# Conditioned attention and SwiGLU layer, then GELU-gated quantised feed-forward layer

A Trainium2 kernel in raw Bass, and a series of changes to it. Each change is traced through the code, then its result is given.

The kernel runs two layers over B batches, with queues for SP, Pool, ACT, DVE and PE inside one Block. The first layer is a software pipeline: `timeline` places every compute stage by a `T_` step, a step modulo 32 gives its position `z`, and three successive batches are in flight at once. The second layer repeats the idea per row tile with `tiles_at`. The Q and K projections are split into high, middle and low bf16 parts, stored to DRAM and reloaded as stacked rows for the score matmuls. Only semaphores order the engines: `need(eng, name, per, b, k)` waits for `b * per + k` counts, so `per` must equal the increments that one batch makes.

## The inputs

The reference program's inputs, by name, type and shape:

~~~text
x: float32 [8, 512, 256]
cond_256: float32 [8, 64]
L0_cond_attn_gamma_w: float32 [256, 64]
L0_cond_attn_beta_w: float32 [256, 64]
L0_cond_W_q: float32 [256, 256]
L0_cond_W_k: float32 [256, 256]
L0_cond_W_v: float32 [256, 256]
L0_cond_W_o: float32 [256, 256]
L0_cond_attn_alpha_w: float32 [256, 64]
L0_cond_ffn_gamma_w: float32 [256, 64]
L0_cond_ffn_beta_w: float32 [256, 64]
L0_cond_gate_w: float32 [1024, 256]
L0_cond_hidden_w: float32 [1024, 256]
L0_cond_out_w: float32 [256, 1024]
L0_cond_out_b: float32 [256]
L0_cond_ffn_alpha_w: float32 [256, 64]
L1_cond_norm_w: float32 [256, 64]
L1_cond_up_w: float32 [2048, 256]
L1_cond_down_w: float32 [256, 1024]
~~~

## The kernel

This version passes the check below. Parts that the changes do not touch are left out, as marked.

~~~python
from contextlib import ExitStack
import concourse.bass as bass
from concourse import mybir
F32 = mybir.dt.float32
F32R = mybir.dt.float32r
F16 = mybir.dt.float16
BF16 = mybir.dt.bfloat16
ALU = mybir.AluOpType
ACT = mybir.ActivationFunctionType
AX_X = mybir.AxisListType.X
P = 128
EPS = 1e-6
QUANT_EPS = 1e-5
ROUND = 12582912.0
P_SHIFT = 6.931471805599453
def build(nc, x, cond, w, out):
    B, S, D = x.shape
    C = cond.shape[1]
    F = w["gate_w"].shape[0]
    H = 16
    DH = D // H
    SCALE = (H / D) ** 0.5
    KD = D // P
    KF = F // P
    TT = S // P
    HT = P // DH
    NPART = 3
    KROWS = 6 * DH
    VW = NPART * DH + 1
    Q_PARTS = (0, 1, 2, 0, 1, 0)
    K_PARTS = (0, 0, 0, 1, 1, 2)
    NCH = 2 * KF
    HALF = S // 2
    STEPS = 2 * H
    T_SQ1, T_XN1, T_XT1, T_H1, T_HH1, T_HL1 = 1, 2, 3, 4, 5, 5
    T_QK, T_V = (7, 8, 10, 11), (12, 13)
    T_MAX = 18
    GROUP = 4
    T_TURN = [T_MAX + 2 * GROUP * (g + 1) for g in range(H // GROUP)]
    T_ST = T_MAX + 11
    T_PV = T_ST + 3
    T_OT = T_PV + STEPS + 1
    T_OP = (T_OT + 3, T_OT + 4)
    T_SQ2, T_XN2, T_XT2, T_H2, T_HH2, T_HL2 = [T_OT + n for n in (6, 7, 8, 9, 10, 10)]
    T_GH = [T_OT + 13 + n - (n > 5) for n in range(NCH)]
    T_DOWN = [t + 2 for t in T_GH]
    T_BIAS = T_OT + 17
    assert T_DOWN[-1] + 1 < 3 * STEPS
    NP_BUF = 4
    ON_DVE = [6, 8, 10, 12, 14, 24]
    N_DVE = len(ON_DVE)
    N_POOL = STEPS - N_DVE
    KINDS = ("attn_gamma_w", "attn_beta_w", "ffn_gamma_w", "ffn_beta_w", "norm_w", "attn_alpha_w", "ffn_alpha_w")
    NSC = 5
    with ExitStack() as ctx:
        def sb(name, shape, dt=F32):
            return ctx.enter_context(nc.sbuf_tensor(name, shape, dt))
        def ps(name, shape, dt=F32):
            return ctx.enter_context(nc.psum_tensor(name, shape, dt))
        def sem(name):
            return ctx.enter_context(nc.semaphore(name))
        parts_d = nc.dram_tensor("parts_d", (B, 2, NPART, D, S), BF16).ap()
        v_d = nc.dram_tensor("v_d", (B, P, TT, H, VW), BF16).ap()
        shift_d = nc.dram_tensor("shift_d", (B, NPART, H * TT, P), BF16).ap()
        alpha_d = nc.dram_tensor("alpha_d", (B, 3 * D), F32).ap()
        x2_d = nc.dram_tensor("x2_d", (B, S, D), F32).ap()
# ... lines 67 to 136 left out
        core = ps("core", [P, 4, 512])
        smb = [core[:, n, :] for n in range(2)]
        stb = [core[:, 2 + n, :] for n in range(2)]
        core_flat = core[:, :, :].rearrange("p a b -> p (a b)")
        pvb = ps("pvb", [P, 512])
        gen = [ps(f"gen{i}", [P, 512]) for i in range(3)]
        xt_bank = gen[0][:, 0:KD * P]
        down_bank = gen[1][:, 0:D]
        qt_bank = pvb[:, :].bitcast(BF16)
        XT_BANK, QK_BANK, V_BANK, OT_BANK, OP_BANK = (2, 0), (0, 1, 1, 2), (0, 2), (0, 1), (1, 2)
        Y_BANK = 2
        wbank = gen + [pvb]
        names = """past raw_load raw_up_load raw_down_load cond_load ob_load ident_set consts_set cond_t cond_tc cw_t cw_tc
        tab_mm tab_copy row_mm row_copy row_ob alpha_stored kones
        wt_t wt_hi wt_lo cur_set cur2_set
        xa_load xr_load al_load sq1 ms1 rs1 xn1 xt1 h32_1 hh1 hl1
        qk_mm qk_h qk_r qk_m qk_l v_mm v_h v_r v_m v_l parts0_st parts1_st v_st stack0_ld stack1_ld v0_ld v1_ld
        smax_mm smax shift_t shift_c shift_st shift_ld
        st_mm exp_ ph_ pl_pool pl_dve pv_mm o_sum o_rec o_norm
        o_t oh ol oproj xt_ x1_ x1b sq2 ms2 rs2 xn2 xt2 h32_2 hh2 hl2
        gh_mm tanh_ u_ a_ ah a_lo y_mm yt x2_ x2_st
        wsum wsum_mm wq_ tern tern_t_ tern_c up_t up_hi up_lo
        x2_ld0 x2_ld1 x2_ld2 x2_ld3 xr_ld0 xr_ld1 xr_ld2 xr_ld3 out_st0 out_st1 out_st2 out_st3
        sq3 ms3 rs3 xn3 xt3 h32_3 hh3 hl3 g_mm v2_mm gelu hmul amax qscale q32_ qi_ q_t q_tc d_mm final
        """.split()
        s = {n: sem(n) for n in names}
        def need(eng, name, per, b, k):
            v = b * per + k
            if isinstance(v, int) and (v <= 0 or b >= B):
                return
            eng.wait_ge(s[name], v)
        def past(eng, b):
            if not isinstance(b, int):
                eng.sem_inc(s["past"], 1)
        def need_low(eng, b, m):
            n = sum(k <= m % STEPS for k in ON_DVE)
            if m % STEPS in ON_DVE:
                need(eng, "pl_dve", N_DVE, b + m // STEPS, n)
            else:
                need(eng, "pl_pool", N_POOL, b + m // STEPS, m % STEPS + 1 - n)
        def run_pipeline(eng, iteration):
            for i in (-1, 0, 1):
                iteration(i, i >= 1, i >= 0, True)
            with eng.Fori(2, B - 1) as i:
                iteration(i, True, True, True)
            for i in (B - 1, B):
                iteration(i, True, i < B, False)
        def timeline(i, prev, here, prep):
            there = (prep, here, prev)
            def at(z, t):
                return [i + 1 - t // STEPS] if t % STEPS == z and there[t // STEPS] else []
            def stream(z, t0):
                third = next(n for n in range(3) if t0 <= z + n * STEPS < t0 + STEPS)
                return [(i + 1 - third, z + third * STEPS - t0)] if there[third] else []
            return at, stream
        L_SQ3, L_XN3, L_XT3, L_H3, L_HH3 = -3, -2, -2, -1, -1
        L_Q, L_QT, L_DOWN = 0, 1, 2
        def tiles_at(i, prev, here, nxt):
            def at(z, lag):
                n = (z - lag) // TT
                return [(i + n, (z - lag) % TT)] if (here, nxt, prev)[n] else []
            return at
        def groups(raw, rows, kchunks, dst):
            tiles = [(r, k) for k in range(kchunks) for r in range(rows)]
            return [([raw(r, k) for r, k in tiles[4 * g:4 * g + 4]],
                     [t[:, :, :].rearrange("p k n -> p (k n)")[:, 512 * g:512 * g + 512] for t in dst])
                    for g in range(len(tiles) // 4)]
        def cols(raw):
            return lambda r, k: raw[:, r, k * P:(k + 1) * P]
        WG = (groups(cols(raw_qkvo), 3 * KD, KD, wqkv)
# ... lines 207 to 209 left out
        WG_UP = groups(cols(raw_up), 2 * KF, KD, wup)
        block = ctx.enter_context(nc.Block())
        def rows_of(t, b):
            return t[bass.ds(b, 1), :, :].rearrange("o (t p) d -> p (o t) d", p=P)
        @block.sync
        def _(sp):
            def need_sp(name, per, b, k):
                need(sp, name, per, b, k)
                past(sp, b)
            sp.dma_start(condr[:, :], cond).then_inc(s["cond_load"], 16)
            for i, n in enumerate(KINDS):
                sp.dma_start(cw[:, i, :, :], w[n].rearrange("(k p) c -> p k c", p=P)).then_inc(s["cond_load"], 16)
            sp.dma_start(obrow[:, :], w["out_b"].rearrange("(o d) -> o d", o=1).broadcast_to([B, D])).then_inc(s["ob_load"], 16)
            for i, n in enumerate(("W_q", "W_k", "W_v", "W_o")):
                sp.dma_start(raw_qkvo[:, KD * i:KD * i + KD, :], w[n].rearrange("(r p) i -> p r i", p=P)).then_inc(s["raw_load"], 16)
            for i, n in enumerate(("gate_w", "hidden_w")):
                sp.dma_start(raw_gh[:, KF * i:KF * i + KF, :], w[n].rearrange("(r p) i -> p r i", p=P)).then_inc(s["raw_load"], 16)
            sp.dma_start(raw_out, w["out_w"].rearrange("(r p) i -> p r i", p=P)).then_inc(s["raw_load"], 16)
            sp.wait_ge(s["row_ob"], 1)
            sp.dma_start(alpha_d, arow[:, :]).then_inc(s["alpha_stored"], 16)
            sp.wait_ge(s["alpha_stored"], 16)
            def stack(b, tile):
                for n in range(2):
                    need_sp(f"parts{n}_st", 16 * KD, b, 16 * (tile + 1))
                need_sp("st_mm", 2 * STEPS, b - 1, HT * 4 * (tile + 1))
                for st, which, parts in ((qst, 0, Q_PARTS), (kst, 1, K_PARTS)):
                    for g, part in enumerate(parts):
                        sp.dma_start(st[g * DH:(g + 1) * DH, tile * HT:(tile + 1) * HT, :],
                                     parts_d[bass.ds(b, 1), which, part, tile * P:(tile + 1) * P, :].rearrange("o (h d) t -> d (o h) t", d=DH)).then_inc(s[f"stack{tile}_ld"], 16)
            def v_load(b, tile):
                need_sp("v_st", 16, b, 16)
                need_sp("pv_mm", STEPS, b - 1, HT * 2 * (tile + 1))
                h0 = tile * HT
                sp.dma_start(vst[:, :, h0:h0 + HT, :],
                             v_d[bass.ds(b, 1), :, :, h0:h0 + HT, :].rearrange("o p t h w -> p (o t) (h w)")).then_inc(s[f"v{tile}_ld"], 16)
# ... lines 245 to 252 left out
            def store_parts(b, j):
                need_sp("qk_l", 2 * KD, b, j + 1)
                sp.dma_start(parts_d[bass.ds(b, 1), j % 2, :, (j // 2) * P:(j // 2 + 1) * P, :].rearrange("o n p t -> p (o n) t"),
                             qk3[:, j % 2, :, :]).then_inc(s[f"parts{j % 2}_st"], 16)
            def store_x2(b):
                need_sp("x2_", 2, b, 2)
                sp.dma_start(rows_of(x2_d, b), x1[:, :, :]).then_inc(s["x2_st"], 16)
            def iteration(i, prev, here, prep):
                last, nxt = i - 1, i + 1
                if not here and prev:
                    sp.wait_ge(s["st_mm"], 2 * STEPS * B)
                    sp.dma_start(raw_down.rearrange("p (r i) -> p r i", i=F), w["down_w"].rearrange("(r p) i -> p r i", p=P)).then_inc(s["raw_down_load"], 16)
                    sp.dma_start(raw_up, w["up_w"].rearrange("(r p) i -> p r i", p=P)).then_inc(s["raw_up_load"], 16)
                if prep:
                    need_sp("sq1", TT, nxt, 0)
                    need_sp("xn1", TT, nxt, 0)
                    sp.dma_start(xa[:, :, :], rows_of(x, nxt)).then_inc(s["xa_load"], 16)
                if not isinstance(i, int) or i >= 2:
                    store_x2(i - 2)
# ... lines 272 to 280 left out
                if prep:
                    store_parts(nxt, 0)
                    store_parts(nxt, 1)
                if here:
                    shift(i, 2)
                if prep:
                    store_parts(nxt, 2)
                    store_parts(nxt, 3)
                    if isinstance(i, int) and i == -1:
                        sp.wait_ge(s["wt_hi"], len(WG))
                        sp.wait_ge(s["wt_lo"], len(WG))
                    stack(nxt, 0)
                    need_sp("v_l", TT // 2, nxt, TT // 2)
                    sp.dma_start(v_d[bass.ds(nxt, 1), :, :, :, :].rearrange("o p t h w -> p (o t h w)"), v3[:, :, :, :]).then_inc(s["v_st"], 16)
                    v_load(nxt, 0)
                if here:
                    shift(i, 3)
                if prep:
                    shift(nxt, 0)
                    stack(nxt, 1)
                if prev and not here:
                    store_x2(last)
            run_pipeline(sp, iteration)
            sp.wait_ge(s["x2_st"], 16 * B)
            def tile_of(t, b, n):
                return t[bass.ds(b, 1), n * P:(n + 1) * P, :].rearrange("o p d -> p (o d)")
# ... lines 307 to 322 left out
        def _(pool):
            pool.memset(ident[:, :], 0.0).then_inc(s["ident_set"], 1)
            pool.memset(ident_bf[:, :], 0.0).then_inc(s["ident_set"], 1)
            pool.wait_ge(s["ident_set"], 2)
            for m in (ident, ident_bf):
                pool.affine_select(out=m[:, :], in_=m[:, :], compare_op=ALU.not_equal, fill=1.0, base=0,
                                   pattern=[[-1, P]], channel_multiplier=1).then_inc(s["ident_set"], 1)
            pool.memset(ones[:, :], 1.0).then_inc(s["consts_set"], 1)
            pool.memset(half_pow[:, :], -0.5).then_inc(s["consts_set"], 1)
            pool.memset(v3[:, :, :, VW - 1:VW], 1.0).then_inc(s["consts_set"], 1)
            pool.wait_ge(s["consts_set"], 3)
            pool.wait_ge(s["wt_lo"], len(WG))
            pool.memset(kst[KROWS:KROWS + NPART, :, :], 1.0).then_inc(s["kones"], 1)
            pool.wait_ge(s["kones"], 1)
            def rstd(b, i):
                need(pool, f"sq{i}", TT, b, TT)
                past(pool, b)
                st = stat[:, i % 2]
                pool.tensor_scalar(st[:, 1, :], st[:, 0, :], 1.0 / D, EPS, ALU.mult, ALU.add).then_inc(s[f"ms{i}"], 1)
                need(pool, f"ms{i}", 1, b, 1)
                pool.tensor_tensor(st[:, 2, :], st[:, 1, :], half_pow[:, :], ALU.pow).then_inc(s[f"rs{i}"], 1)
            def h_lo(b, i, h):
                for k in range(KD):
                    need(pool, f"hh{i}", KD, b, k + 1)
                    pool.tensor_tensor(h[1][:, k, :], h32[:, k, :], h[0][:, k, :].bitcast(F32), ALU.subtract).then_inc(s[f"hl{i}"], 1)
            def low(b, m):
                need(pool, "ph_", STEPS, b, m + 1)
                need(pool, "pv_mm", STEPS, b, m + 1 - NP_BUF)
                pool.tensor_tensor(pl[:, m % NP_BUF, :], p32[:, m % NP_BUF, :], ph[:, m % NP_BUF, :], ALU.subtract).then_inc(s["pl_pool"], 1)
            def qk_parts(b, j):
                need(pool, "qk_m", 2 * KD, b, j + 1)
                pool.tensor_tensor(qk3[:, j % 2, 2, :], rest[j], qk3[:, j % 2, 1, :], ALU.subtract).then_inc(s["qk_l"], 1)
            def v_parts(b, j):
                need(pool, "v_m", TT // 2, b, j + 1)
                res = rest[2 + j].rearrange("p (t h d) -> p t h d", t=2, h=H)
                pool.tensor_tensor(v3[:, 2 * j:2 * j + 2, :, 2 * DH:3 * DH], res, v3[:, 2 * j:2 * j + 2, :, DH:2 * DH], ALU.subtract).then_inc(s["v_l"], 1)
            def bias(b):
                need(pool, "xn2", TT, b, TT)
                need(pool, "al_load", 16, b, 16)
                pool.tensor_tensor(x1[:, :, :], x1[:, :, :], al[:, 2 * D:3 * D].unsqueeze(1).broadcast_to([P, TT, D]), ALU.add).then_inc(s["x1b"], 1)
            def a_low(b, n):
                need(pool, "ah", NCH, b, n + 1)
                need(pool, "y_mm", NCH, b, n - 1)
                pool.tensor_tensor(a2[1][:, n % 2, :], a32[:, n % 2, :], a2[0][:, n % 2, :].bitcast(F32), ALU.subtract).then_inc(s["a_lo"], 1)
            def iteration(i, *there):
                at, stream = timeline(i, *there)
                for z in range(STEPS):
                    for b in at(z, T_SQ1):
                        rstd(b, 1)
                    for b in at(z, T_SQ2):
                        rstd(b, 2)
                    for n, t in enumerate(T_GH):
                        for b in at(z, t + 2):
                            a_low(b, n)
                    for b in at(z, T_HL1):
                        h_lo(b, 1, hp)
                    for b in at(z, T_HL2):
                        h_lo(b, 2, hs)
                    for j, t in enumerate(T_QK):
                        for b in at(z, t + 2):
                            qk_parts(b, j)
                    for j, t in enumerate(T_V):
# ... lines 385 to 392 left out
            def rstd_b(b, t):
                need(pool, "sq3", TT, b, t + 1)
                past(pool, b)
                pool.tensor_scalar(stat[:, 0, 1, t:t + 1], stat[:, 0, 0, t:t + 1], 1.0 / D, EPS, ALU.mult, ALU.add).then_inc(s["ms3"], 1)
                need(pool, "ms3", TT, b, t + 1)
                pool.tensor_tensor(stat[:, 0, 2, t:t + 1], stat[:, 0, 1, t:t + 1], half_pow[:, 0:1], ALU.pow).then_inc(s["rs3"], 1)
            def h_lo_b(b, t):
                need(pool, "hh3", TT, b, t + 1)
                a = slice(t * P, (t + 1) * P)
                pool.tensor_tensor(hs[1][:, :, a], h32[:, :, a], hs[0][:, :, a].bitcast(F32), ALU.subtract).then_inc(s["hl3"], 1)
            def integers(b, t):
                need(pool, "q32_", TT, b, t + 1)
                need(pool, "q_t", TT, b, t - 1)
                past(pool, b)
                pool.tensor_scalar(qi[t % 2], q32[t % 2], -ROUND, 1.0, ALU.add, ALU.mult).then_inc(s["qi_"], 1)
            def iteration_b(i, *there):
                at = tiles_at(i, *there)
# ... lines 410 to 418 left out
        def _(act):
            def split_hi(gs, t_sem, hi_sem, lo_sem):
                for g, (_, dst) in enumerate(gs):
                    act.wait_ge(s[t_sem], g + 1)
                    act.copy(dst[0], wbank[g % 4][:, :]).then_inc(s[hi_sem], 1)
            split_hi(WG, "wt_t", "wt_hi", "wt_lo")
            def squares(b, i, src):
                for t in range(TT):
                    act.activation(xn[:, t, :], src[:, t, :], ACT.Square, accum_out=stat[:, i % 2, 0, t:t + 1]).then_inc(s[f"sq{i}"], 1)
            def h_hi(b, i, h):
                for k in range(KD):
                    need(act, f"h32_{i}", KD, b, k + 1)
                    act.copy(h[0][:, k, :], h32[:, k, :]).then_inc(s[f"hh{i}"], 1)
            def exp(b, m):
                for k in range(2):
                    need(act, "st_mm", 2 * STEPS, b, 2 * m + k + 1)
                    if k == 0:
                        need_low(act, b, m - NP_BUF)
                    act.activation(p32[:, m % NP_BUF, k * S:(k + 1) * S], stb[k], ACT.Exp, scale=SCALE).then_inc(s["exp_"], 1)
            def high(b, m):
                need(act, "exp_", 2 * STEPS, b, 2 * m + 2)
                need(act, "pv_mm", STEPS, b, m + 1 - NP_BUF)
                act.copy(ph[:, m % NP_BUF, :], p32[:, m % NP_BUF, :]).then_inc(s["ph_"], 1)
            def tanh(b, n):
                need(act, "gh_mm", NCH, b, n + 1)
                if n == 0:
                    need(act, "qk_l", 2 * KD, b + 2, 2)
                need(act, "u_", NCH, b, n - 1)
                act.activation(th[:, n % 2, :], gen[n % 2][:, 0:HALF], ACT.Tanh, scale=0.5).then_inc(s["tanh_"], 1)
            def a_high(b, n):
                need(act, "a_", NCH, b, n + 1)
                need(act, "y_mm", NCH, b, n - 1)
                act.copy(a2[0][:, n % 2, :], a32[:, n % 2, :]).then_inc(s["ah"], 1)
            def qk_high(b, j):
                need(act, "qk_mm", 2 * KD, b, j + 1)
                need(act, f"parts{j % 2}_st", 16 * KD, b, 16 * (j // 2))
                act.copy(qk3[:, j % 2, 0, :], gen[QK_BANK[j]][:, :]).then_inc(s["qk_h"], 1)
            def v_high(b, j):
                need(act, "v_mm", TT // 2, b, j + 1)
                need(act, "v_st", 16, b, 0)
                act.copy(v3[:, 2 * j:2 * j + 2, :, 0:DH], gen[V_BANK[j]][:, :].rearrange("p (t h d) -> p t h d", t=2, h=H)).then_inc(s["v_h"], 1)
            def qk_middle(b, j):
                need(act, "qk_r", 2 * KD, b, j + 1)
                act.copy(qk3[:, j % 2, 1, :], rest[j]).then_inc(s["qk_m"], 1)
            def v_middle(b, j):
                need(act, "v_r", TT // 2, b, j + 1)
                act.copy(v3[:, 2 * j:2 * j + 2, :, DH:2 * DH], rest[2 + j].rearrange("p (t h d) -> p t h d", t=2, h=H)).then_inc(s["v_m"], 1)
            def o_high(b):
                need(act, "gh_mm", NCH, b, 0)
                for k in range(KD):
                    need(act, "o_t", KD, b, k + 1)
                    act.copy(hs[0][:, k, :], gen[OT_BANK[k]][:, :]).then_inc(s["oh"], 1)
            def iteration(i, *there):
                at, stream = timeline(i, *there)
                for z in range(STEPS):
                    for j, t in enumerate(T_QK):
                        for b in at(z, t + 1):
                            qk_high(b, j)
                    for j, t in enumerate(T_V):
                        for b in at(z, t + 1):
                            v_high(b, j)
                    for b in at(z, T_OT + 1):
                        o_high(b)
                    for n, t in enumerate(T_GH):
                        for b in at(z, t + 1):
                            tanh(b, n)
                        for b in at(z, t + 2):
                            a_high(b, n)
                    for b, m in stream(z, T_ST):
                        exp(b, m)
                    for j, t in enumerate(T_QK):
                        for b in at(z, t + 2):
                            qk_middle(b, j)
                    for j, t in enumerate(T_V):
                        for b in at(z, t + 2):
                            v_middle(b, j)
                    for b in at(z, T_SQ1):
                        need(act, "xa_load", 16, b, 16)
                        need(act, "v_l", TT // 2, b, 0)
                        need(act, "xt2", KD, b - 3, KD)
                        squares(b, 1, xa)
                    for b in at(z, T_HH1):
                        need(act, "v_mm", TT // 2, b, 0)
                        h_hi(b, 1, hp)
                    for b in at(z, T_SQ2):
                        need(act, "x1_", 2, b, 2)
                        need(act, "xt1", KD, b + 2, KD)
                        squares(b, 2, x1)
                    for b in at(z, T_HH2):
                        h_hi(b, 2, hs)
                    for b, m in stream(z, T_ST + 1):
# ... lines 510 to 512 left out
            def iteration_b(i, *there):
                at = tiles_at(i, *there)
                for z in range(TT):
                    for b, t in at(z, L_HH3):
                        need(act, "h32_3", KD * TT, b, KD * (t + 1))
                        need(act, "v2_mm", 2 * TT, b, 2 * (t + 1 - TT))
                        a = slice(t * P, (t + 1) * P)
                        act.copy(hs[0][:, :, a], h32[:, :, a]).then_inc(s["hh3"], 1)
                    for b, t in at(z, L_SQ3):
                        need(act, f"x2_ld{t}", 16, b, 16)
# ... lines 523 to 531 left out
        def _(dve):
            dve.wait_ge(s["cond_t"], 1)
            dve.tensor_copy(condT[:, :], gen[0][0:C, 0:B]).then_inc(s["cond_tc"], 1)
            dve.wait_ge(s["cw_t"], 1)
            n_cwT = len(KINDS) * D
            dve.tensor_copy(p32_flat[0:C, n_cw:n_cw + n_cwT], core_flat[0:C, 0:n_cwT]).then_inc(s["cw_tc"], 1)
            dve.wait_ge(s["tab_mm"], 1)
            nt = NSC * KD
            dve.tensor_copy(table[:, 0:nt - KD, :].rearrange("p n b -> p (n b)"), gen[1][:, 0:(nt - KD) * B]).then_inc(s["tab_copy"], 1)
            dve.tensor_scalar(table[:, nt - KD:nt, :].rearrange("p n b -> p (n b)"), gen[1][:, (nt - KD) * B:nt * B], 1.0, None, ALU.add).then_inc(s["tab_copy"], 1)
            dve.wait_ge(s["row_mm"], 1)
            dve.tensor_copy(arow[:, 0:2 * D], pvb[0:B, :]).then_inc(s["row_copy"], 1)
            dve.wait_ge(s["row_copy"], 1)
            dve.wait_ge(s["ob_load"], 16)
            dve.tensor_tensor(arow[:, 2 * D:3 * D], arow[:, D:2 * D], obrow[:, :], ALU.mult).then_inc(s["row_ob"], 1)
            def split_lo(gs, hi_sem, lo_sem):
                for g, (_, dst) in enumerate(gs):
                    dve.wait_ge(s[hi_sem], g + 1)
                    dve.tensor_tensor(dst[1], wbank[g % 4][:, :], dst[0].bitcast(F32), ALU.subtract).then_inc(s[lo_sem], 1)
            split_lo(WG, "wt_hi", "wt_lo")
            dve.wait_ge(s["tab_copy"], 2)
            def xnorm(b, i, src):
                need(dve, f"rs{i}", 1, b, 1)
                for t in range(TT):
                    dve.tensor_scalar(xn[:, t, :], src[:, t, :], stat[:, i % 2, 2, t:t + 1], None, ALU.mult).then_inc(s[f"xn{i}"], 1)
            def affine(b, i, gamma, beta, c):
                for k in range(KD):
# ... lines 559 to 565 left out
            def tiles(t):
                return t.rearrange("p (t d) -> p t d", t=2)
            def scaled(name, to, src, col):
                dve.tensor_tensor(tiles(to), tiles(src[:, :]),
                                  al[:, col:col + D].unsqueeze(1).broadcast_to([P, 2, D]), ALU.mult).then_inc(s[name], 1)
            def maxima(b, n):
                need(dve, "smax_mm", 2 * STEPS, b, n + 1)
                dve.tensor_reduce(negmax[:, n // TT, n % TT:n % TT + 1], smb[n % 2], AX_X, ALU.max, negate=True).then_inc(s["smax"], 1)
            def shift_parts(b, g):
                ng = H // GROUP
                need(dve, "shift_t", ng, b, g + 1)
                dve.tensor_scalar(shift32[:, 0, :], smb[0][0:GROUP * TT, 0:P], P_SHIFT / SCALE, None, ALU.add).then_inc(s["shift_c"], 1)
                need(dve, "shift_st", 16 * ng, b, 16 * g)
                need(dve, "shift_c", 5 * ng, b, 5 * g + 1)
                dve.tensor_copy(shift3[:, 0, :], shift32[:, 0, :]).then_inc(s["shift_c"], 1)
                need(dve, "shift_c", 5 * ng, b, 5 * g + 2)
                dve.tensor_tensor(shift32[:, 1, :], shift32[:, 0, :], shift3[:, 0, :], ALU.subtract).then_inc(s["shift_c"], 1)
                need(dve, "shift_c", 5 * ng, b, 5 * g + 3)
                dve.tensor_copy(shift3[:, 1, :], shift32[:, 1, :]).then_inc(s["shift_c"], 1)
                need(dve, "shift_c", 5 * ng, b, 5 * g + 4)
                dve.tensor_tensor(shift3[:, 2, :], shift32[:, 1, :], shift3[:, 1, :], ALU.subtract).then_inc(s["shift_c"], 1)
            def low(b, m):
                need(dve, "ph_", STEPS, b, m + 1)
                need(dve, "pv_mm", STEPS, b, m + 1 - NP_BUF)
                dve.tensor_tensor(pl[:, m % NP_BUF, :], p32[:, m % NP_BUF, :], ph[:, m % NP_BUF, :], ALU.subtract).then_inc(s["pl_dve"], 1)
            def heads_out(b, r):
# ... lines 592 to 601 left out
                for k in range(2):
                    h = 2 * r + k
                    dve.tensor_tensor(o[:, :, h * DH:(h + 1) * DH], osum[:, k * TT:(k + 1) * TT, :],
                                      orec[:, k * TT:(k + 1) * TT].unsqueeze(2).broadcast_to([P, TT, DH]), ALU.mult).then_inc(s["o_norm"], 1)
            def qk_rest(b, j):
                need(dve, "qk_h", 2 * KD, b, j + 1)
                dve.tensor_tensor(rest[j], gen[QK_BANK[j]][:, :], qk3[:, j % 2, 0, :], ALU.subtract).then_inc(s["qk_r"], 1)
            def v_rest(b, j):
                need(dve, "v_h", TT // 2, b, j + 1)
                need(dve, "qk_l", 2 * KD, b, 3 + j)
                dve.tensor_tensor(rest[2 + j].rearrange("p (t h d) -> p t h d", t=2, h=H),
                                  gen[V_BANK[j]][:, :].rearrange("p (t h d) -> p t h d", t=2, h=H),
                                  v3[:, 2 * j:2 * j + 2, :, 0:DH], ALU.subtract).then_inc(s["v_r"], 1)
            def o_low(b):
                for k in range(KD):
                    need(dve, "oh", KD, b, k + 1)
                    dve.tensor_tensor(hs[1][:, k, :], gen[OT_BANK[k]][:, :], hs[0][:, k, :].bitcast(F32), ALU.subtract).then_inc(s["ol"], 1)
            def first_residual(b, c):
                if c == 0:
# ... lines 621 to 626 left out
                need(dve, "xt_", 2, b, c + 1)
                dve.tensor_tensor(x1[:, 2 * c:2 * c + 2, :], tiles(xt[c]), xr[:, 2 * c:2 * c + 2, :], ALU.add).then_inc(s["x1_"], 1)
            def swiglu(b, n):
                need(dve, "tanh_", NCH, b, n + 1)
                dve.scalar_tensor_tensor(out=ug[:, n % 2, :], in0=th[:, n % 2, :], scalar=1.0,
                                         in1=gen[n % 2][:, 0:HALF], op0=ALU.add, op1=ALU.mult).then_inc(s["u_"], 1)
                need(dve, "u_", NCH, b, n + 1)
                need(dve, "a_lo", NCH, b, n - 1)
                dve.scalar_tensor_tensor(out=a32[:, n % 2, :], in0=ug[:, n % 2, :], scalar=0.5,
                                         in1=gen[n % 2][:, HALF:2 * HALF], op0=ALU.mult, op1=ALU.mult).then_inc(s["a_"], 1)
            def second_residual(b, c):
                if c == 0:
                    need(dve, "x1b", 1, b, 1)
                need(dve, "y_mm", NCH, b, KF * (c + 1))
                scaled("yt", h32[:, c, :], gen[Y_BANK], D)
                need(dve, "yt", 2, b, c + 1)
                dve.tensor_tensor(x1[:, 2 * c:2 * c + 2, :], tiles(h32[:, c, :]), x1[:, 2 * c:2 * c + 2, :], ALU.add).then_inc(s["x2_"], 1)
            def iteration(i, *there):
                at, stream = timeline(i, *there)
                for z in range(STEPS):
                    for c in range(2):
                        for b in at(z, T_DOWN[KF * (c + 1) - 1] + 1):
                            second_residual(b, c)
                    for b, m in stream(z, T_PV + 1):
                        if m % 4 == 3:
                            heads_out(b, m // 4)
                    for g, t in enumerate(T_TURN):
                        for b in at(z, t):
                            shift_parts(b, g)
                    for b, m in stream(z, T_MAX):
                        maxima(b, 2 * m)
                    for n, t in enumerate(T_GH):
                        for b in at(z, t + 1):
                            swiglu(b, n)
                    for b, m in stream(z, T_MAX):
                        maxima(b, 2 * m + 1)
                    for b in at(z, T_XN1):
                        dve.tensor_copy(cur[:, 0, :].unsqueeze(2), table[:, :, bass.ds(b, 1)]).then_inc(s["cur_set"], 1)
                        xnorm(b, 1, xa)
                    for b in at(z, T_H1):
                        need(dve, "cur_set", 1, b, 1)
                        affine(b, 1, 0, 1, 0)
                    for c in range(2):
                        for b in at(z, T_OP[c] + 1):
                            first_residual(b, c)
                    for b in at(z, T_XN2):
                        dve.tensor_copy(cur[:, 1, :].unsqueeze(2), table[:, :, bass.ds(b, 1)]).then_inc(s["cur2_set"], 1)
# ... lines 674 to 677 left out
                        affine(b, 2, 2, 3, 1)
                    for b, m in stream(z, T_ST + 1):
                        if m in ON_DVE:
                            low(b, m)
                    for b in at(z, T_OT + 1):
                        o_low(b)
                    for j, t in enumerate(T_QK):
                        for b in at(z, t + 1):
                            qk_rest(b, j)
                    for j, t in enumerate(T_V):
                        for b in at(z, t + 1):
                            v_rest(b, j)
            run_pipeline(dve, iteration)
            dve.wait_ge(s["raw_down_load"], 16)
            dve.tensor_reduce(wabs[:, :], raw_down, AX_X, ALU.add, apply_absolute_value=True).then_inc(s["wsum"], 1)
            dve.wait_ge(s["wsum_mm"], 1)
            dve.tensor_scalar(wmean[:, :], gen[0][:, 0:1], 1.0 / (D * F), QUANT_EPS, ALU.mult, ALU.max).then_inc(s["wq_"], 1)
            dve.wait_ge(s["wq_"], 1)
            dve.reciprocal(winv[:, :], wmean[:, :]).then_inc(s["wq_"], 1)
            dve.wait_ge(s["wq_"], 2)
            dve.tensor_scalar(tern_t, raw_down, winv[:, 0:1], 1.0, ALU.mult, ALU.min).then_inc(s["wq_"], 1)
            dve.wait_ge(s["wq_"], 3)
            dve.tensor_scalar(raw_down, tern_t, -1.0, ROUND, ALU.max, ALU.add).then_inc(s["wq_"], 1)
            dve.wait_ge(s["wq_"], 4)
            dve.tensor_scalar(tern, raw_down, ROUND, None, ALU.subtract).then_inc(s["tern"], 1)
            dve.wait_ge(s["tern_t_"], 1)
            dve.tensor_copy(wdown[:, :, :].rearrange("p k n -> p (k n)"), core_flat[:, 0:KD * P * KF // 2].bitcast(BF16)).then_inc(s["tern_c"], 1)
            split_lo(WG_UP, "up_hi", "up_lo")
            def norm_b(b, t):
                if t == 0:
                    need(dve, "h32_3", KD * TT, b, 0)
                    dve.tensor_copy(cur[:, 0, :].unsqueeze(2), table[:, :, bass.ds(b, 1)]).then_inc(s["cur_set"], 1)
                need(dve, "rs3", TT, b, t + 1)
                dve.tensor_scalar(xn[:, t, :], xa[:, t, :], stat[:, 0, 2, t:t + 1], None, ALU.mult).then_inc(s["xn3"], 1)
            def scale_b(b, t):
                need(dve, "xt3", TT, b, t + 1)
                if t == 0:
                    need(dve, "cur_set", 1, b, B + 1)
                for k in range(KD):
                    dve.tensor_scalar(h32[:, k, t * P:(t + 1) * P], xt_bank[:, k * P:(k + 1) * P], cur[:, 0, 4 * KD + k:4 * KD + k + 1],
                                      None, ALU.mult).then_inc(s["h32_3"], 1)
            def h_mul(b, t, c):
                need(dve, "gelu", 2 * TT, b, 2 * t + c + 1)
                need(dve, "v2_mm", 2 * TT, b, 2 * t + c + 1)
                dve.tensor_tensor(hb[t % 2][:, c * S:(c + 1) * S], stb[c], ge[:, c, 0:S], ALU.mult).then_inc(s["hmul"], 1)
            def quantise(b, t):
                need(dve, "hmul", 2 * TT, b, 2 * t + 2)
                q = [qs[:, t, n:n + 1] for n in range(4)]
                dve.tensor_reduce(q[0], hb[t % 2], AX_X, ALU.max, apply_absolute_value=True).then_inc(s["amax"], 1)
                need(dve, "amax", TT, b, t + 1)
                dve.tensor_scalar(q[1], q[0], QUANT_EPS, 1.0 / 127.0, ALU.max, ALU.mult).then_inc(s["qscale"], 1)
                need(dve, "qscale", 3 * TT, b, 3 * t + 1)
                dve.reciprocal(q[2], q[1]).then_inc(s["qscale"], 1)
                dve.tensor_scalar(q[3], q[1], wmean[:, 0:1], None, ALU.mult).then_inc(s["qscale"], 1)
                need(dve, "qscale", 3 * TT, b, 3 * t + 3)
                need(dve, "qi_", TT, b, t - 1)
                dve.tensor_scalar(q32[t % 2], hb[t % 2], q[2], ROUND, ALU.mult, ALU.add).then_inc(s["q32_"], 1)
            def q_copy(b, t):
                need(dve, "q_t", TT, b, t + 1)
                need(dve, "d_mm", TT, b, t - 1)
                dve.tensor_scalar(qT[t % 2], qt_bank, 127.0, -128.0, ALU.min, ALU.max).then_inc(s["q_tc"], 1)
            def finish(b, t):
                need(dve, "d_mm", TT, b, t + 1)
                need(dve, f"xr_ld{t}", 16, b, 16)
                need(dve, f"out_st{t}", 16, b, 0)
                dve.scalar_tensor_tensor(out=x1[:, t, :], in0=down_bank, scalar=qs[:, t, 3:4],
                                         in1=xr[:, t, :], op0=ALU.mult, op1=ALU.add).then_inc(s["final"], 1)
            def iteration_b(i, *there):
                at = tiles_at(i, *there)
# ... lines 747 to 764 left out
            def exact(out_, terms, start=True, stop=True, **kw):
                passes = [(l[a], r[c]) for l, r in terms for a, c in ((0, 0), (0, 1), (1, 0))]
                for i, (l, r) in enumerate(passes):
                    last = pe.matmul(out_, l, r, start=start and i == 0, stop=stop and i == len(passes) - 1, **kw)
                return last
# ... lines 770 to 786 left out
            def transpose_weights(gs, t_sem, lo_sem):
                for g, (src, _) in enumerate(gs):
                    if g >= 4:
                        pe.wait_ge(s[lo_sem], g - 3)
                    for i, a in enumerate(src):
                        last = pe.transpose(wbank[g % 4][:, i * P:(i + 1) * P], a, ident[:, :])
                    last.then_inc(s[t_sem], 1)
# ... lines 794 to 797 left out
            def norm_t(b, i):
                need(pe, f"xn{i}", TT, b, TT)
                for k in range(KD):
                    for t in range(TT):
                        last = pe.transpose(gen[XT_BANK[k]][:, t * P:(t + 1) * P], xn[:, t, k * P:(k + 1) * P], ident[:, :])
                    last.then_inc(s[f"xt{i}"], 1)
            def col(pair, k, a, n):
                return [t[:, k, a:a + n] for t in pair]
            def scores_max(b, n):
                if n % (2 * TT * HT // 2) == 0:
                    tile = n // (TT * HT)
                    need(pe, f"stack{tile}_ld", 192, b, 192)
                need(pe, "smax", 2 * STEPS, b, n - 1)
                h, q = n // TT, n % TT
                pe.matmul(smb[n % 2], qst[0:KROWS, h, q * P:(q + 1) * P], kst[0:KROWS, h, :], start=True, stop=True).then_inc(s["smax_mm"], 1)
            def shift_turn(b, g):
                need(pe, "smax", 2 * STEPS, b, TT * GROUP * (g + 1))
                pe.transpose(smb[0][0:GROUP * TT, 0:P], negmax[:, g * GROUP:(g + 1) * GROUP, :].rearrange("p h t -> p (h t)"), ident[:, :]).then_inc(s["shift_t"], 1)
# ... lines 816 to 956 left out
            def norm_t_b(b, t):
                need(pe, "xn3", TT, b, t + 1)
                need(pe, "h32_3", KD * TT, b, KD * t)
                for k in range(KD):
                    last = pe.transpose(xt_bank[:, k * P:(k + 1) * P], xn[:, t, k * P:(k + 1) * P], ident[:, :])
                last.then_inc(s["xt3"], 1)
            def unit(b, t, c):
                if c == 0:
                    need(pe, "hl3", TT, b, t + 1)
                for bank, first, sem_, free in ((smb[c], F, "g_mm", "gelu"), (stb[c], 0, "v2_mm", "hmul")):
                    need(pe, free, 2 * TT, b, 2 * t + c - 1)
                    exact(bank, [(col(hs, k, t * P, P), col(wup, k, first + c * S, S)) for k in range(KD)]).then_inc(s[sem_], 1)
            def q_transpose(b, t):
                need(pe, "qi_", TT, b, t + 1)
                need(pe, "q_tc", TT, b, t)
                for j in range(KF):
                    last = pe.transpose(qt_bank[:, j * P:(j + 1) * P], qi[t % 2][:, j * P:(j + 1) * P], ident_bf[:, :])
                last.then_inc(s["q_t"], 1)
            def down(b, t):
                need(pe, "q_tc", TT, b, t + 1)
                need(pe, "final", TT, b, t)
                for j in range(KF):
                    last = pe.matmul(down_bank, qT[t % 2][:, j * P:(j + 1) * P], wdown[:, j, :], start=(j == 0), stop=(j == KF - 1))
                last.then_inc(s["d_mm"], 1)
# ... lines 981 to 997 left out
_INS = ["x", "cond_256"] + ["L0_cond_" + n for n in _L0] + ["L1_cond_" + n for n in _L1]
def kernel(**inputs):
# ... lines 1000 to 1004 left out
    for name in _INS:
        a = _np.ascontiguousarray(inputs[name])
        arrays[f"in_{name}_dram"] = a
        aps[name] = nc.dram_tensor(f"in_{name}_dram", a.shape, mybir.dt.from_np(a.dtype), kind="ExternalInput").ap()
    out = nc.dram_tensor("out_dram", arrays["in_x_dram"].shape, F32, kind="ExternalOutput").ap()
# ... lines 1010 to 1014 left out
~~~

## The check

Each version is built for the chip and then run in the instruction-level simulator with its race detector on. The run must end, and the outputs must be finite and agree with the reference within bounds. A version can fail by a data race (a PSUM bank conflict among them), a semaphore race, a deadlock, NaN or inf, wrong values, a read of memory that it has not written, or a refusal by the build. The simulator fills memory that was never written with NaN and refuses most reads of bytes that still belong to an earlier tile.

## Change 1, to the kernel above

This one passes the check and is taken as given; some later changes start from it.

~~~diff
--- before.py
+++ after.py
@@ -32,7 +32,7 @@
     NCH = 2 * KF
     HALF = S // 2
     STEPS = 2 * H
-    T_SQ1, T_XN1, T_XT1, T_H1, T_HH1, T_HL1 = 1, 2, 3, 4, 5, 5
+    T_SQ1, T_XN1, T_XT1, T_H1, T_HH1, T_HL1 = 1, 2, 3, 4, 5, 6
     T_QK, T_V = (7, 8, 10, 11), (12, 13)
     T_MAX = 18
     GROUP = 4
@@ -41,13 +41,13 @@
     T_PV = T_ST + 3
     T_OT = T_PV + STEPS + 1
     T_OP = (T_OT + 3, T_OT + 4)
-    T_SQ2, T_XN2, T_XT2, T_H2, T_HH2, T_HL2 = [T_OT + n for n in (6, 7, 8, 9, 10, 10)]
-    T_GH = [T_OT + 13 + n - (n > 5) for n in range(NCH)]
+    T_SQ2, T_XN2, T_XT2, T_H2, T_HH2, T_HL2 = [T_OT + n for n in (5, 7, 8, 9, 10, 11)]
+    T_GH = [T_OT + 13 + n * 15 // 16 for n in range(NCH)]
     T_DOWN = [t + 2 for t in T_GH]
     T_BIAS = T_OT + 17
     assert T_DOWN[-1] + 1 < 3 * STEPS
     NP_BUF = 4
-    ON_DVE = [6, 8, 10, 12, 14, 24]
+    ON_DVE = [4, 7, 9, 12, 15, 17, 26]
     N_DVE = len(ON_DVE)
     N_POOL = STEPS - N_DVE
     KINDS = ("attn_gamma_w", "attn_beta_w", "ffn_gamma_w", "ffn_beta_w", "norm_w", "attn_alpha_w", "ffn_alpha_w")
@@ -369,7 +369,7 @@
                 for z in range(STEPS):
                     for b in at(z, T_SQ1):
                         rstd(b, 1)
-                    for b in at(z, T_SQ2):
+                    for b in at(z, T_SQ2 + 1):
                         rstd(b, 2)
                     for n, t in enumerate(T_GH):
                         for b in at(z, t + 2):
@@ -472,9 +472,13 @@
                 at, stream = timeline(i, *there)
                 for z in range(STEPS):
                     for j, t in enumerate(T_QK):
+                        for b in at(z, t + 2):
+                            qk_middle(b, j)
                         for b in at(z, t + 1):
                             qk_high(b, j)
                     for j, t in enumerate(T_V):
+                        for b in at(z, t + 2):
+                            v_middle(b, j)
                         for b in at(z, t + 1):
                             v_high(b, j)
                     for b in at(z, T_OT + 1):
@@ -486,12 +490,6 @@
                             a_high(b, n)
                     for b, m in stream(z, T_ST):
                         exp(b, m)
-                    for j, t in enumerate(T_QK):
-                        for b in at(z, t + 2):
-                            qk_middle(b, j)
-                    for j, t in enumerate(T_V):
-                        for b in at(z, t + 2):
-                            v_middle(b, j)
                     for b in at(z, T_SQ1):
                         need(act, "xa_load", 16, b, 16)
                         need(act, "v_l", TT // 2, b, 0)
@@ -655,10 +653,6 @@
                             shift_parts(b, g)
                     for b, m in stream(z, T_MAX):
                         maxima(b, 2 * m)
-                    for n, t in enumerate(T_GH):
-                        for b in at(z, t + 1):
-                            swiglu(b, n)
-                    for b, m in stream(z, T_MAX):
                         maxima(b, 2 * m + 1)
                     for b in at(z, T_XN1):
                         dve.tensor_copy(cur[:, 0, :].unsqueeze(2), table[:, :, bass.ds(b, 1)]).then_inc(s["cur_set"], 1)
@@ -687,6 +681,9 @@
                     for j, t in enumerate(T_V):
                         for b in at(z, t + 1):
                             v_rest(b, j)
+                    for n, t in enumerate(T_GH):
+                        for b in at(z, t + 1):
+                            swiglu(b, n)
             run_pipeline(dve, iteration)
             dve.wait_ge(s["raw_down_load"], 16)
             dve.tensor_reduce(wabs[:, :], raw_down, AX_X, ALU.add, apply_absolute_value=True).then_inc(s["wsum"], 1)
~~~

## Change 2, on top of change 1

~~~diff
--- before.py
+++ after.py
@@ -42,7 +42,7 @@
     T_OT = T_PV + STEPS + 1
     T_OP = (T_OT + 3, T_OT + 4)
     T_SQ2, T_XN2, T_XT2, T_H2, T_HH2, T_HL2 = [T_OT + n for n in (5, 7, 8, 9, 10, 11)]
-    T_GH = [T_OT + 13 + n * 15 // 16 for n in range(NCH)]
+    T_GH = [T_OT + 13 + n - (n > 5) for n in range(NCH)]
     T_DOWN = [t + 2 for t in T_GH]
     T_BIAS = T_OT + 17
     assert T_DOWN[-1] + 1 < 3 * STEPS
@@ -290,7 +290,7 @@
                         sp.wait_ge(s["wt_hi"], len(WG))
                         sp.wait_ge(s["wt_lo"], len(WG))
                     stack(nxt, 0)
-                    need_sp("v_l", TT // 2, nxt, TT // 2)
+                    need_sp("v_l", TT, nxt, TT)
                     sp.dma_start(v_d[bass.ds(nxt, 1), :, :, :, :].rearrange("o p t h w -> p (o t h w)"), v3[:, :, :, :]).then_inc(s["v_st"], 16)
                     v_load(nxt, 0)
                 if here:
~~~

The change restores the earlier T_GH spacing and makes the SP queue's wait before the v_d store count TT increments of v_l per batch. Two things are to be checked: whether v_parts increments v_l TT times per batch, and whether swiglu, last in the DVE step, posts a_ and u_ without a cyclic wait at the two entries of T_GH that share a step.

`v_parts(b, j)` posts `v_l` once for each `j`, and `j` is 0 or 1, so a batch adds 2. In `iteration(-1)`, `nxt` is 0 and `need_sp("v_l", TT, nxt, TT)` asks for 4. Counts 3 and 4 belong to batch 1: Pool needs `v_m` from `v_middle(1, j)`, which needs `v_r` from `v_rest(1, j)`, which needs `v_h` from `v_high(1, j)`. `v_high` first waits `need(act, "v_st", 16, b, 0)`, 16 counts from the `v_d` store that SP issues after the `v_l` wait. The circle is closed: SP waits for batch 1, and batch 1 waits for SP.

`v_load(nxt, 0)`, `shift(nxt, 0)` and `stack(nxt, 1)` lie behind that line too. `scores_max` cannot pass `n` 32 without `stack1_ld`. With these loads missing, batch 0's score stage stops, DVE in `maxima` at `smax_mm` and ACT in `exp` at `st_mm`.

At the second place, `T_GH[5]` and `T_GH[6]` are both 83, but `swiglu` first stands in step 79, which `timeline` gives only to `iteration(1)` and later. The queues stop before it.

Verdict: it deadlocks.

Result: the version deadlocked.

~~~text
DeadlockException: Deadlock detected!
simulate(): machine quiescent with 60 timeline(s) still parked — deadlock:
  core 0 I-1787: parked on SemWait { wait: SyncWait { sync_type: semaphore, id: 158, ant_name: Some("st_mm"), wait_mode: sem_ge_imm, wait_value: Some(1), wait_reg: None }, receive_overhead_ns: 8 }
  core 0 I-1789: parked on DeviceAcquire { device: Engine { engine: Activation, component: WAIT_STAGE }, role: OTHER, parts: DeviceParts { mask: 65535, mode: 0 } }
  core 0 I-1791: parked on DeviceAcquire { device: Engine { engine: Activation, component: WAIT_STAGE }, role: OTHER, parts: DeviceParts { mask: 65535, mode: 0 } }
  core 0 I-1793: parked on DeviceAcquire { device: Engine { engine: Activation, component: WAIT_STAGE }, role: OTHER, parts: DeviceParts { mask: 65535, mode: 0 } }
[cut]
~~~

## Change 3, on top of change 1

~~~diff
--- before.py
+++ after.py
@@ -42,7 +42,7 @@
     T_OT = T_PV + STEPS + 1
     T_OP = (T_OT + 3, T_OT + 4)
     T_SQ2, T_XN2, T_XT2, T_H2, T_HH2, T_HL2 = [T_OT + n for n in (5, 7, 8, 9, 10, 11)]
-    T_GH = [T_OT + 13 + n * 15 // 16 for n in range(NCH)]
+    T_GH = [T_OT + 13 + n - (n > 5) for n in range(NCH)]
     T_DOWN = [t + 2 for t in T_GH]
     T_BIAS = T_OT + 17
     assert T_DOWN[-1] + 1 < 3 * STEPS
@@ -492,7 +492,7 @@
                         exp(b, m)
                     for b in at(z, T_SQ1):
                         need(act, "xa_load", 16, b, 16)
-                        need(act, "v_l", TT // 2, b, 0)
+                        need(act, "v_l", TT, b, 0)
                         need(act, "xt2", KD, b - 3, KD)
                         squares(b, 1, xa)
                     for b in at(z, T_HH1):
~~~

The change restores the earlier T_GH spacing and makes ACT's wait before squares(b, 1, xa) count TT increments of v_l per batch. Two things are to be checked: whether the two entries of T_GH that share a step leave swiglu and its partners free of a cyclic wait, and whether v_parts increments v_l often enough for the threshold TT * b to be reached.

`T_GH[5]` and `T_GH[6]` are both 83, so `swiglu` 5 and 6 stand in step 84. `tanh(b, 6)` needs `u_` 5, from `swiglu(b, 4)` in step 83. `swiglu(b, 6)` needs `a_lo` 5, which follows `ah` 5 from `a_high(b, 4)`, which needs `a_` 5 from step 83. These chains lead back one DVE step. The first chunk's step, 79, has `there[2]`, which is `prev`, so it first occurs in `iteration(1)`.

`v_parts` posts `v_l` once per `j`, 2 a batch. For batch 0 the new threshold is 0 and `need` returns. In `iteration(0)`, `at(z, T_SQ1)` gives `b` 1 at `z` 1, and ACT waits for `v_l` 4 with 2 posted. The other two come from `v_parts(1, 0)` and `v_parts(1, 1)`, which wait for `v_m` from ACT's `v_middle(1, j)`. Those copies stand at `z` 14 and 15, behind the wait on ACT's own in-order queue. ACT waits for Pool, and Pool for ACT. `squares(b, 1, xa)` never posts batch 1's `sq1`, so `rs1` stops DVE's `xnorm`, and `qk_l` stops SP's `store_parts`.

Verdict: it deadlocks.

Result: the version deadlocked.

~~~text
DeadlockException: Deadlock detected!
simulate(): machine quiescent with 25 timeline(s) still parked — deadlock:
  core 0 I-128: parked on SemWait { wait: SyncWait { sync_type: semaphore, id: 139, ant_name: Some("qk_l"), wait_mode: sem_ge_imm, wait_value: Some(5), wait_reg: None }, receive_overhead_ns: 0 }
  core 0 I-1819: parked on DeviceAcquire { device: Engine { engine: Activation, component: WAIT_STAGE }, role: OTHER, parts: DeviceParts { mask: 65535, mode: 0 } }
  core 0 I-1819: parked on SemWait { wait: SyncWait { sync_type: semaphore, id: 144, ant_name: Some("v_l"), wait_mode: sem_ge_imm, wait_value: Some(4), wait_reg: None }, receive_overhead_ns: 8 }
  core 0 I-1820: parked on DeviceAcquire { device: Engine { engine: Activation, component: WAIT_STAGE }, role: OTHER, parts: DeviceParts { mask: 65535, mode: 0 } }
[cut]
~~~

## Change 4, to the kernel above

~~~diff
--- before.py
+++ after.py
@@ -41,8 +41,8 @@
     T_PV = T_ST + 3
     T_OT = T_PV + STEPS + 1
     T_OP = (T_OT + 3, T_OT + 4)
-    T_SQ2, T_XN2, T_XT2, T_H2, T_HH2, T_HL2 = [T_OT + n for n in (6, 7, 8, 9, 10, 10)]
-    T_GH = [T_OT + 13 + n - (n > 5) for n in range(NCH)]
+    T_SQ2, T_XN2, T_XT2, T_H2, T_HH2, T_HL2 = [T_OT + n for n in (5, 7, 8, 9, 10, 11)]
+    T_GH = [T_OT + 13 + n * 15 // 16 for n in range(NCH)]
     T_DOWN = [t + 2 for t in T_GH]
     T_BIAS = T_OT + 17
     assert T_DOWN[-1] + 1 < 3 * STEPS
~~~

The change moves T_SQ2 one step earlier and T_HL2 one step later, and respaces T_GH so that its first two entries share a step. Two things are to be checked: whether tanh and swiglu release gen[n % 2] without a cyclic wait under that spacing, and whether first_residual, squares and rstd(b, 2), now in one step, form a chain of x1_ and sq2 waits without a cycle.

`T_GH` becomes 78, 78, 79 up to 92. `tanh` and `swiglu` of chunks 0 and 1 share step 79 but use `gen[0]` and `gen[1]`, and separate halves of `th`. `tanh(b, 2)` in step 80 needs `u_` 1, posted in step 79. On DVE `swiglu(b, 0)` follows `maxima` 58, whose `scores_max` needs `smax` 57 from step 78. Chunk 2, at 79, reuses `gen[0]` in its release step. The kernel above passes with that distance: chunk 4 releases in step 83 and chunk 6 has `T_GH` 83, with `swiglu` behind the same `maxima(b, 2 * m)`. The diff reorders no call within a step, so PE reaches that matmul by the same order.

`T_OP[1] + 1` and `T_SQ2` are both 70. DVE's `first_residual(b, 1)` posts the second `x1_`; ACT's `squares(b, 2, x1)` waits for 2 and posts four `sq2`; Pool's `rstd(b, 2)` waits for `TT` and posts `rs2`; DVE's `xnorm` takes it in step 72. The other wait, `xt1` of batch `b + 2`, belongs to `z` 3, ahead of `z` 6. The chain runs one way.

Verdict: it passes the check.

Result: the version passed the check.
